# A change to a kernel

A Trainium2 kernel in Tile for eight cores. Each change is traced through the code before it is run; then its result is given, and at the end why.

## The inputs

From the reference program:

~~~python
kernel_name = 'mk_seq_postln_d1_jaxref_r4_69a562'
_drawn_inputs = setup_float32
def setup_float32(seed: int=0):
    np.random.seed(seed)
    _w = jnp.asarray
    def _L0_attn_setup():
        import jax, jax.numpy as jnp
        import numpy as np
        B, L, D = (2, 512, 256)
        H, HD = (16, 64)
        LD = 64
        key = jax.random.key(0)
        ks = jax.random.split(key, 6)
        s = lambda fan_in: 1.0 / np.sqrt(fan_in)
        x_bld = jax.random.normal(ks[0], (B, L, D), dtype=jnp.float32)
        Wq = jax.random.normal(ks[1], (D, H, HD), dtype=jnp.float32) * s(D)
        Wkv_down = jax.random.normal(ks[2], (D, LD), dtype=jnp.float32) * s(D)
        Wk_up = jax.random.normal(ks[3], (LD, H, HD), dtype=jnp.float32) * s(LD)
        Wv_up = jax.random.normal(ks[4], (LD, H, HD), dtype=jnp.float32) * s(LD)
        Wout = jax.random.normal(ks[5], (H, HD, D), dtype=jnp.float32) * s(H * HD)
        return {'x_bld': x_bld, 'Wq': Wq, 'Wkv_down': Wkv_down, 'Wk_up': Wk_up, 'Wv_up': Wv_up, 'Wout': Wout}
    _L0_attn_in = _L0_attn_setup()
    def _L0_ffn_setup():
        import math
        import jax, jax.numpy as jnp
        import numpy as np
        CAPACITY_FACTOR = 1.25
        key = jax.random.key(0)
        ks = jax.random.split(key, 5)
        B, S, H, F, E = (4, 1024, 256, 256, 32)
        scale_in = 1.0 / math.sqrt(H)
        scale_mid = 1.0 / math.sqrt(F)
        return {'x': jax.random.normal(ks[0], (B, S, H), dtype=jnp.float32), 'w_router': jax.random.normal(ks[1], (H, E), dtype=jnp.float32) * scale_in, 'w_gate': jax.random.normal(ks[2], (E, H, F), dtype=jnp.float32) * scale_in, 'w_up': jax.random.normal(ks[3], (E, H, F), dtype=jnp.float32) * scale_in, 'w_down': jax.random.normal(ks[4], (E, F, H), dtype=jnp.float32) * scale_mid}
    _L0_ffn_in = _L0_ffn_setup()
    _d = {'L0_attn_x_bld': _L0_attn_in['x_bld'], 'L0_attn_Wq': _L0_attn_in['Wq'], 'L0_attn_Wkv_down': _L0_attn_in['Wkv_down'], 'L0_attn_Wk_up': _L0_attn_in['Wk_up'], 'L0_attn_Wv_up': _L0_attn_in['Wv_up'], 'L0_attn_Wout': _L0_attn_in['Wout'], 'L0_ffn_w_router': _L0_ffn_in['w_router'], 'L0_ffn_w_gate': _L0_ffn_in['w_gate'], 'L0_ffn_w_up': _L0_ffn_in['w_up'], 'L0_ffn_w_down': _L0_ffn_in['w_down']}
    _x0 = _d['L0_attn_x_bld']
    _d['L0_attn_x_bld'] = jax.random.normal(jax.random.fold_in(jax.random.key(0), 1), (8, 1024, 256), dtype=_x0.dtype)
    del _x0
    return _d
def setup_float32(seed=0):
    import zlib
    import numpy as np
    out = dict(_drawn_inputs(seed))
    spreads = {}
    factors = {}
    for name, (base, spread) in spreads.items():
        noise = np.random.default_rng([zlib.crc32(name.encode()), seed]).standard_normal(out[name].shape)
        drawn = base * np.exp(spread * noise) if base else spread * noise
        out[name] = jnp.asarray(drawn.astype(out[name].dtype))
    for name, factor in factors.items():
        out[name] = (out[name] * factor).astype(out[name].dtype)
    return out
def setup_inputs():
    return {k: jnp.asarray(v).astype(jnp.bfloat16) for k, v in setup_float32(0).items()}
~~~

## The kernel

This version passes the check below.

~~~python
from collections import deque
import numpy as np
import concourse.bass as bass
import concourse.tile as tile
from concourse.libnrt import get_dma_mask_from_physical, logical_to_physical_core_id
from concourse.replica_groups import CoreAddress
from concourse import mybir
BF = mybir.dt.bfloat16
F16 = mybir.dt.float16
F32 = mybir.dt.float32
I32 = mybir.dt.int32
U32 = mybir.dt.uint32
ACT = mybir.ActivationFunctionType
ALU = mybir.AluOpType
AX = mybir.AxisListType
L, D, H, LD, E, F = 1024, 256, 16, 64, 32, 256
NP = H // 2
CAP = 320
S = 32
NJ = E * S // 128
EPS = 1e-5
GROUPS = [(0, 3), (3, 3), (6, 2)]
ALLC = [list(range(8))]
def input_shard_spec():
    return {"L0_attn_x_bld": (("core_a", "core_b", "hbm"), None, None)}
def kernel(tc, ins, outs):
    nc = tc.nc
    x = ins["L0_attn_x_bld"]
    Wq, Wkvd, Wku, Wvu, Wo = (ins["L0_attn_" + n] for n in ("Wq", "Wkv_down", "Wk_up", "Wv_up", "Wout"))
    Wr, Wg, Wu, Wd = (ins["L0_ffn_w_" + n] for n in ("router", "gate", "up", "down"))
    out = outs[0]
    with (
        tc.sbuf_pool(name="const", bufs=1) as cp,
        tc.sbuf_pool(name="work", bufs=2) as wp,
        tc.sbuf_pool(name="pp", bufs=10) as pp,
        tc.tile_pool(name="dram", bufs=1, space=bass.MemoryType.DRAM) as dp,
        tc.tile_pool(name="ps_s", bufs=5, space=bass.MemoryType.PSUM) as ps_s,
        tc.tile_pool(name="ps_y", bufs=1, space=bass.MemoryType.PSUM) as ps_y,
        tc.tile_pool(name="ps_m", bufs=2, space=bass.MemoryType.PSUM) as ps_m,
    ):
        xv = x[0].rearrange("(t p) d -> p t d", p=128)
        xt = [cp.tile([128, n, D], BF, name=f"xt{g}") for g, (_, n) in enumerate(GROUPS)]
        wqv = Wq.rearrange("(k p) h e -> p k (h e)", p=128)
        wqa = cp.tile([128, 2, 128], BF, name="wqa")
        wqb = cp.tile([128, 2, 384], BF, name="wqb")
        wqc = cp.tile([128, 2, 512], BF, name="wqc")
        wku = cp.tile([64, H * LD], BF, name="wku")
        wkv1 = cp.tile([128, 2, 64], BF, name="wkv1")
        wvu = cp.tile([64, H * LD], BF, name="wvu")
        wo = cp.tile([128, NP, D], BF, name="wo", tag="r")
        wr = cp.tile([128, 2, E], BF, name="wr")
        nc.sync.dma_start(xt[0][:], xv[:, 0:3, :])
        nc.scalar.dma_start(wqa[:], wqv[:, :, 0:128])
        nc.scalar.dma_start(wku[:], Wku.rearrange("c h e -> c (h e)"))
        nc.sync.dma_start(wkv1[:], Wkvd.rearrange("(k p) c -> p k c", p=128))
        nc.sync.dma_start(xt[1][:], xv[:, 3:6, :])
        nc.scalar.dma_start(wqb[:], wqv[:, :, 128:512])
        nc.sync.dma_start(xt[2][:], xv[:, 6:8, :])
        nc.sync.dma_start(wqc[:], wqv[:, :, 512:1024])
        nc.sync.dma_start(wvu[:], Wvu.rearrange("c h e -> c (h e)"))
        nc.sync.dma_start(wo[:], Wo.rearrange("(a b) e o -> (b e) a o", b=2))
        nc.sync.dma_start(wr[:], Wr.rearrange("(k p) e -> p k e", p=128))
        def wqs(p, k):
            if p == 0:
                return wqa[:, k, :]
            if p < 4:
                return wqb[:, k, (p - 1) * 128 : p * 128]
            return wqc[:, k, (p - 4) * 128 : (p - 3) * 128]
        ident = cp.tile([128, 128], BF, name="ident")
        nc.gpsimd.memset(ident[:], 0.0)
        nc.gpsimd.affine_select(ident[:], ident[:], [[-1, 128]], ALU.not_equal, 1.0, base=0, channel_multiplier=1)
        bd = cp.tile([128, NP, 128], BF, name="bd", tag="bd")
        nc.gpsimd.memset(bd[:], 0.0)
        wvT = cp.tile([128, NP, 128], BF, name="wvT")
        nc.gpsimd.memset(wvT[:], 0.0)
        tri = cp.tile([128, 128], BF, name="tri")
        nc.gpsimd.memset(tri[:], 1.0)
        nc.gpsimd.affine_select(tri[:], tri[:], [[1, 128]], ALU.is_gt, 0.0, base=0, channel_multiplier=-1)
        ones = cp.tile([128, 128], BF, name="ones")
        nc.gpsimd.memset(ones[:], 1.0)
        iot = cp.tile([128, E * S], F16, name="iot")
        nc.gpsimd.iota(iot[:], [[1, E * S]], base=0, channel_multiplier=0, allow_small_or_imprecise_dtypes=True)
        iof = cp.tile([128, E], F32, name="iof")
        nc.gpsimd.iota(iof[:], [[1, E]], base=0, channel_multiplier=0, allow_small_or_imprecise_dtypes=True)
        one0 = cp.tile([16, 128], F32, name="one0")
        nc.gpsimd.memset(one0[:], 0.0)
        nc.gpsimd.memset(one0[0:1, :], 1.0)
        zt = cp.tile([128, 1, D], BF, name="zt")
        nc.gpsimd.memset(zt[:], 0.0)
        wgu = cp.tile([128, E, 2, 2 * F], BF, name="wgu")
        wd = cp.tile([128, E, 2, D], BF, name="wd")
        xs = [dp.tile([E * S, D], BF, name=f"xs{g}") for g in range(2)]
        ys = [dp.tile([E * S, D], BF, name=f"ys{g}") for g in range(2)]
        for c in range(0, E, 4):
            nc.sync.dma_start(wgu[:, c : c + 4, :, 0:F], Wg[c : c + 4].rearrange("e (k p) f -> p e k f", p=128))
            nc.sync.dma_start(wgu[:, c : c + 4, :, F : 2 * F], Wu[c : c + 4].rearrange("e (k p) f -> p e k f", p=128))
            nc.sync.dma_start(wd[:, c : c + 4], Wd[c : c + 4].rearrange("e (k p) f -> p e k f", p=128))
            if c in (4, 8):
                nc.sync.dma_start(xs[c // 4 - 1][:].rearrange("(a p) d -> p a d", p=128), zt[:].broadcast_to([128, NJ, D]))
        pid = nc.sync.partition_id()
        below = nc.inline_tensor(np.tril(np.ones((8, 8), np.float32), -1), name="below_tab")
        rmask = cp.tile([16, 8], F32, name="rmask")
        nc.sync.dma_start(rmask[:], below[bass.ds(pid, 1), :].broadcast_to([16, 8]))
        load = {"a": 0.0, "v": 0.0}
        def vcopy(o, i):
            nc.vector.tensor_copy(o, i)
        def acopy(o, i):
            nc.scalar.activation(o, i, ACT.Copy)
        def evac(o, i):
            cols = int(np.prod(i.shape[1:]))
            a, v = cols / 1.2 + 51, cols / 0.96 + 65
            if load["a"] + a < load["v"] + v:
                load["a"] += a
                acopy(o, i)
            else:
                load["v"] += v
                vcopy(o, i)
        wkvd = cp.tile([128, 2, 128], BF, name="wkvd")
        xT = [cp.tile([128, 2, n * 128], BF, name=f"xT{g}") for g, (_, n) in enumerate(GROUPS)]
        latT = [cp.tile([128, n * 128], BF, name=f"latT{g}") for g, (_, n) in enumerate(GROUPS)]
        lat = [cp.tile([128, n, LD + 1], BF, name=f"lat{g}") for g, (_, n) in enumerate(GROUPS)]
        tile_of = {}
        for g, (t0, n) in enumerate(GROUPS):
            for t in range(n):
                tile_of[t0 + t] = (g, t)
        def prep_x(g, cpy):
            n = GROUPS[g][1]
            pt = ps_m.tile([128, 2, n * 128], BF, name="pxt", tag="m")
            for t in range(n):
                for k in range(2):
                    nc.tensor.transpose(pt[:, k, t * 128 : t * 128 + 128], xt[g][:, t, k * 128 : k * 128 + 128], ident[:])
            cpy(xT[g][:], pt[:])
        def prep_lat(g, cpy):
            n = GROUPS[g][1]
            pl = ps_m.tile([128, n * 128], F32, name="pl", tag="m")
            for k in range(2):
                nc.tensor.matmul(pl[:], wkvd[:, k, :], xT[g][:, k, :], start=k == 0, stop=k == 1)
            cpy(latT[g][:], pl[:])
            nc.vector.memset(lat[g][:, :, LD : LD + 1], 1.0)
            pn = ps_m.tile([128, n, LD], F32, name="pn", tag="m")
            for t in range(n):
                for k in range(2):
                    nc.tensor.matmul(pn[:, t, :], xT[g][:, k, t * 128 : t * 128 + 128], wkvd[:, k, 0:LD], start=k == 0, stop=k == 1)
            vcopy(lat[g][:, :, 0:LD], pn[:])
        wqT = cp.tile([128, NP, 256], BF, name="wqT", tag="wqT")
        wqf = [cp.tile([128, 2, 128], BF, name=f"wqf{p}") for p in range(NP)]
        def blockdiag(dst, src):
            pv = ps_m.tile([128, NP, 64], BF, name="pv", tag="m")
            for p in range(NP):
                nc.tensor.transpose(pv[:, p, :], src[:, p * 128 : p * 128 + 128], ident[0:64, 0:64])
            vcopy(dst[0:64, :, 0:64], pv[0:64])
            vcopy(dst[64:128, :, 64:128], pv[64:128])
        def fold_t(p0, p1, cpy):
            pq = ps_m.tile([128, p1 - p0, 256], BF, name="pq", tag="m")
            for p in range(p0, p1):
                for k in range(2):
                    nc.tensor.transpose(pq[:, p - p0, k * 128 : k * 128 + 128], wqs(p, k), ident[:])
            cpy(wqT[:, p0:p1, :], pq[:])
        def fold_q(p, cpy):
            pw = ps_m.tile([128, 2, 128], F32, name="pw", tag="m")
            for k in range(2):
                nc.tensor.matmul(pw[:, k, :], wqT[:, p, k * 128 : k * 128 + 128], bd[:, p, :], start=True, stop=True)
            cpy(wqf[p][:], pw[:])
        w2 = cp.tile([128, NP, D], BF, name="w2")
        def fold_out(p):
            pw = ps_m.tile([128, 2, D], F32, name="pw2", tag="m")
            for j in range(2):
                nc.tensor.matmul(pw[:, j, :], wvT[:, p + j, :], wo[:, p + j, :], start=True, stop=True)
            vcopy(w2[:, p : p + 2, :], pw[:])
        qTs = {}
        def proj(g, p):
            W = GROUPS[g][1] * 128
            pq = ps_m.tile([128, W], F32, name="pqp", tag="m")
            for k in range(2):
                nc.tensor.matmul(pq[:], wqf[p][:, k, :], xT[g][:, k, :], start=k == 0, stop=k == 1)
            qT = wp.tile([128, W], BF, name="qT", tag="qT", bufs=4)
            evac(qT[:], pq[:])
            qTs[g, p] = qT
        yns = [cp.tile([128, n, H * LD], BF, name=f"yn{g}", tag=f"yn{g % 2}") for g, (_, n) in enumerate(GROUPS)]
        rcs = cp.tile([128, len(GROUPS), NP, 6], F32, name="rcs")
        pys = {}
        def score(batch):
            tiles = []
            for segs in batch:
                ss = [ps_s.tile([128, 512], F32, name="s", tag="s") for _ in range(2)]
                for g, p, kt, q0, nq, o in segs:
                    kg, kk = tile_of[kt]
                    for h in range(2):
                        nc.tensor.matmul(
                            ss[h][:, o * 128 : (o + nq) * 128],
                            latT[kg][64 * h : 64 * h + 64, kk * 128 : kk * 128 + 128],
                            qTs[g, p][64 * h : 64 * h + 64, q0 * 128 : (q0 + nq) * 128],
                            start=True,
                            stop=True,
                        )
                tiles.append(ss)
            res = []
            for segs, ss in zip(batch, tiles):
                w = (segs[-1][5] + segs[-1][4]) * 128
                pts = []
                for h in range(2):
                    pt = pp.tile([128, 512], BF, name="pt", tag="p")
                    load["a"] += w / 1.2 + 51
                    nc.scalar.activation(pt[:, 0:w], ss[h][:, 0:w], ACT.Exp, scale=0.125)
                    dg = [o for g, p, kt, q0, nq, o in segs if kt == GROUPS[g][0] + q0]
                    while dg:
                        m = 1
                        while m < len(dg) and dg[m] == dg[0] + m:
                            m += 1
                        v = pt[:, dg[0] * 128 : (dg[0] + m) * 128].rearrange("p (m q) -> p m q", m=m)
                        nc.gpsimd.affine_select(v, v, [[0, m], [1, 128]], ALU.is_ge, 0.0, base=0, channel_multiplier=-1)
                        dg = dg[m:]
                    pts.append(pt)
                res.append((segs, pts))
            return res
        def pv_parts(batch):
            parts = []
            for segs, pts in batch:
                for sg in segs:
                    if not parts or parts[-1][0] != sg[:2]:
                        parts.append((sg[:2], []))
                    parts[-1][1].append((sg, pts))
            return parts
        def pv(part):
            (g, p), items = part
            t0, n = GROUPS[g]
            first = (g, p) not in pys
            if first:
                pys[g, p] = ps_y.tile([128, n, 2, LD + 1], F32, name="py", tag="y")
            py = pys[g, p]
            for (_, _, kt, q0, nq, o), pts in items:
                kg, kk = tile_of[kt]
                for h in range(2):
                    for qt in range(q0, q0 + nq):
                        nc.tensor.matmul(
                            py[:, qt, h, :],
                            pts[h][:, (o + qt - q0) * 128 : (o + qt - q0 + 1) * 128],
                            lat[kg][:, kk, :],
                            start=first,
                            stop=kt == max(0, t0 + qt - 1),
                            skip_group_check=True,
                        )
                        first = False
            sg = items[-1][0]
            if (g, p, sg[2], sg[3] + sg[4] - 1) in lastb:
                rc = rcs[:, g, p, 0 : 2 * n].rearrange("p (q h o) -> p q h o", h=2, o=1)
                nc.vector.reciprocal(rc, py[:, :, :, LD : LD + 1])
                nc.vector.tensor_tensor(
                    yns[g][:, :, p * 128 : p * 128 + 128].rearrange("p q (h c) -> p q h c", h=2),
                    py[:, :, :, 0:LD],
                    rc.broadcast_to([128, n, 2, LD]),
                    ALU.mult,
                )
                load["v"] += 102 + n * 128 / 0.96 + 70
                return p == NP - 1
            return False
        def rsqrt(var, n, tag):
            ve = wp.tile([128, n], F32, name="ve", tag=tag + "ve")
            nc.vector.tensor_scalar(ve[:], var, EPS, None, ALU.add)
            ti = wp.tile([128, n], I32, name="ti", tag=tag + "ti")
            nc.vector.tensor_scalar(ti[:], ve[:].bitcast(I32), 1, None, ALU.arith_shift_right)
            y = wp.tile([128, n], F32, name="y", tag=tag + "y")
            nc.vector.tensor_scalar(y[:].bitcast(I32), ti[:], -1.0, float(0x5F3759DF), ALU.mult, ALU.add)
            for _ in range(2):
                a = wp.tile([128, n], F32, name="a", tag=tag + "a")
                nc.vector.tensor_tensor(a[:], y[:], y[:], ALU.mult)
                nc.vector.scalar_tensor_tensor(a[:], a[:], -0.5, ve[:], ALU.mult, ALU.mult)
                y2 = wp.tile([128, n], F32, name="y2", tag=tag + "y")
                nc.vector.scalar_tensor_tensor(y2[:], a[:], 1.5, y[:], ALU.add, ALU.mult)
                y = y2
            return y
        def layernorm(r, n, o, tag):
            st = wp.tile([128, n, 6], F32, name="st", tag=tag + "st")
            mv = wp.tile([128, n, 2], F32, name="mv", tag=tag + "mv")
            for t in range(n):
                nc.vector.bn_stats(st[:, t, :], r[:, t, :])
                nc.vector.bn_aggr(mv[:, t, :], st[:, t, :])
            rs = rsqrt(mv[:, :, 1], n, tag)
            for t in range(n):
                nc.vector.tensor_scalar(o[:, t, :], r[:, t, :], mv[:, t, 0:1], rs[:, t : t + 1], ALU.subtract, ALU.mult)
        st_ = {}
        state = {"hold": 0, "tail": False}
        def post(g, tail):
            t0, n = GROUPS[g]
            c1 = acopy if tail else evac
            r = cp.tile([128, n, D], F32, name=f"r{g}", tag="r")
            for t in range(n):
                pyt = ps_m.tile([128, NP, 128], BF, name="pyt", tag="m")
                for p in range(NP):
                    nc.tensor.transpose(pyt[:, p, :], yns[g][:, t, p * 128 : p * 128 + 128], ident[:])
                yT = wp.tile([128, NP, 128], BF, name="yT", tag="yT")
                c1(yT[:], pyt[:])
                yield 520
                po = ps_m.tile([128, D], F32, name="po", tag="m")
                for p in range(NP):
                    nc.tensor.matmul(po[:], yT[:, p, :], w2[:, p, :], start=p == 0, stop=p == NP - 1)
                nc.vector.tensor_tensor(r[:, t, :], po[:], xt[g][:, t, :], ALU.add)
                yield 1050
            x1 = cp.tile([128, n, D], BF, name=f"x1{g}")
            layernorm(r, n, x1, "l1")
            yield -4
            x1T = cp.tile([128, 2, n * 128], BF, name=f"x1T{g}", tag="x1T")
            px = ps_m.tile([128, 2, n * 128], BF, name="px", tag="m")
            for t in range(n):
                for k in range(2):
                    nc.tensor.transpose(px[:, k, t * 128 : t * 128 + 128], x1[:, t, k * 128 : k * 128 + 128], ident[:])
            c1(x1T[:], px[:])
            yield 390
            pl = ps_m.tile([128, n, E], F32, name="plg", tag="m")
            for t in range(n):
                for k in range(2):
                    nc.tensor.matmul(pl[:, t, :], x1T[:, k, t * 128 : t * 128 + 128], wr[:, k, :], start=k == 0, stop=k == 1)
            lg = wp.tile([128, n, E], F32, name="lg", tag="lg")
            vcopy(lg[:], pl[:])
            mx = wp.tile([128, n, 8], F32, name="mx", tag="mx")
            ix = wp.tile([128, n, 8], U32, name="ix", tag="ix")
            for t in range(n):
                nc.vector.max(mx[:, t, :], lg[:, t, :])
                nc.vector.max_index(ix[:, t, :], mx[:, t, :], lg[:, t, :])
            ixf = wp.tile([128, n, 1], F32, name="ixf", tag="ixf")
            vcopy(ixf[:], ix[:, :, 0:1])
            oh = cp.tile([128, n, E], BF, name=f"oh{g}")
            nc.vector.tensor_tensor(
                oh[:], iof[:].unsqueeze(1).broadcast_to([128, n, E]), ixf[:].broadcast_to([128, n, E]), ALU.is_equal
            )
            yield -3
            pr = ps_m.tile([128, n + 1, E], F32, name="pr", tag="m")
            for t in range(n):
                for u in range(t):
                    nc.tensor.matmul(pr[:, t, :], ones[:], oh[:, u, :], start=u == 0, stop=False)
                nc.tensor.matmul(pr[:, t, :], tri[:], oh[:, t, :], start=t == 0, stop=True)
            for t in range(n):
                nc.tensor.matmul(pr[:, n, :], ones[:], oh[:, t, :], start=t == 0, stop=t == n - 1)
            cnt = cp.tile([128, E], F32, name=f"cnt{g}")
            vcopy(cnt[:], pr[:, n, :])
            tmp = wp.tile([128, n, E], F32, name="tmp", tag="tmp")
            nc.vector.tensor_tensor(tmp[:], pr[:, 0:n, :], oh[:], ALU.mult)
            rk = cp.tile([128, n, 1], F32, name=f"rk{g}")
            nc.vector.tensor_reduce(rk[:], tmp[:], AX.X, ALU.add)
            big = wp.tile([128, n, 1], F32, name="big", tag="big")
            nc.vector.tensor_scalar(big[:], rk[:], float(S), 1.0e6, ALU.is_ge, ALU.mult)
            nc.vector.tensor_tensor(big[:], big[:], rk[:], ALU.add)
            slf = cp.tile([128, n, 1], F32, name=f"slf{g}")
            nc.vector.scalar_tensor_tensor(slf[:], ixf[:], float(S), big[:], ALU.mult, ALU.add)
            lm = wp.tile([128, n, E], F32, name="lm", tag="lm")
            nc.vector.tensor_tensor(lm[:], lg[:], mx[:, :, 0:1].broadcast_to([128, n, E]), ALU.subtract)
            le = wp.tile([128, n, E], F32, name="le", tag="le")
            nc.scalar.activation(le[:], lm[:], ACT.Exp)
            st_[g] = dict(x1=x1, oh=oh, cnt=cnt, rk=rk, slf=slf, le=le)
        def gate(g):
            n = GROUPS[g][1]
            gs = wp.tile([128, n, 1], F32, name="gs", tag="gs")
            nc.vector.tensor_reduce(gs[:], st_[g]["le"][:], AX.X, ALU.add)
            gt = cp.tile([128, n, 1], F32, name=f"gt{g}")
            nc.vector.reciprocal(gt[:], gs[:])
            st_[g]["gt"] = gt
        def ffn(xsT, yl):
            def up(j):
                if state["tail"]:
                    pg = ps_s.tile([128, 512], F32, name="pg", tag="s")
                else:
                    pg = ps_m.tile([128, 512], F32, name="pg", tag="m")
                for k in range(2):
                    for i in range(4):
                        nc.tensor.matmul(
                            pg[32 * i : 32 * i + 32, :],
                            xsT[:, k, j * 128 + i * S : j * 128 + (i + 1) * S],
                            wgu[:, 4 * j + i, k, :],
                            start=k == 0,
                            stop=k == 1,
                            skip_group_check=True,
                            tile_position=(0, 32 * i),
                        )
                th = wp.tile([128, F], BF, name="th", tag="th")
                load["a"] += 270
                load["v"] += 670
                nc.scalar.activation(th[:], pg[:, 0:F], ACT.Tanh, scale=0.5)
                sg = wp.tile([128, F], BF, name="sg", tag="sg")
                nc.vector.scalar_tensor_tensor(sg[:], th[:], 1.0, pg[:, 0:F], ALU.add, ALU.mult)
                h = wp.tile([128, F], BF, name="h", tag="h", bufs=4)
                nc.vector.scalar_tensor_tensor(h[:], sg[:], 0.5, pg[:, F : 2 * F], ALU.mult, ALU.mult)
                return h
            def tr(j, h):
                ph = ps_m.tile([128, 2, 128], BF, name="ph", tag="m")
                for f in range(2):
                    nc.tensor.transpose(ph[:, f, :], h[:, f * 128 : f * 128 + 128], ident[:])
                hT = wp.tile([128, 2, 128], BF, name="hT", tag="hT", bufs=3)
                (acopy if state["tail"] else evac)(hT[:], ph[:])
                return hT
            def down(j, hT):
                pd = ps_m.tile([128, D], F32, name="pd", tag="m")
                for f in range(2):
                    for i in range(4):
                        nc.tensor.matmul(
                            pd[32 * i : 32 * i + 32, :],
                            hT[:, f, i * S : i * S + S],
                            wd[:, 4 * j + i, f, :],
                            start=f == 0,
                            stop=f == 1,
                            skip_group_check=True,
                            tile_position=(0, 32 * i),
                        )
                (evac if not state["tail"] else acopy if j % 2 else vcopy)(yl[:, j, :], pd[:])
            hs, hTs = {}, {}
            for j in range(NJ + 4):
                if j < NJ:
                    hs[j] = up(j)
                if 0 <= j - 4 < NJ:
                    down(j - 4, hTs.pop(j - 4))
                yield 900
                if 0 <= j - 2 < NJ:
                    hTs[j - 2] = tr(j - 2, hs.pop(j - 2))
                    yield 150
        def moe_dma(g):
            n = GROUPS[g][1]
            x1, slf = st_[g]["x1"], st_[g]["slf"]
            sl = cp.tile([128, n], U32, name=f"sl{g}")
            vcopy(sl[:], slf[:, :, 0])
            gate(g)
            yield -1
            prev = []
            for t in range(n):
                sc = nc.gpsimd.indirect_dma_start(
                    out=xs[g][:],
                    out_offset=bass.IndirectOffsetOnAxis(ap=sl[:, t : t + 1], axis=0),
                    in_=x1[:, t, :],
                    in_offset=None,
                    bounds_check=E * S - 1,
                    oob_is_err=False,
                )
                for a in prev:
                    tc.declare_no_dep(sc.ins, a.ins, reason="distinct rows")
                prev.append(sc)
                yield -1
            xsl = cp.tile([128, NJ, D], BF, name=f"xsl{g}", tag="xsl")
            ld = nc.sync.dma_start(xsl[:], xs[g][:].rearrange("(a p) d -> p a d", p=128))
            for a in prev:
                tc.add_manual_dep(
                    ld.ins, a.ins.name, mybir.DependencyInfo(mybir.DependencyClass.Sync, mybir.DependencyReason.DATA), reason="scattered rows"
                )
            yield -6
            xsT = cp.tile([128, 2, E * S], BF, name=f"xsT{g}", tag="xsT")
            for a in range(0, NJ, 4):
                pz = ps_m.tile([128, 2, 512], BF, name="pz", tag="m")
                for i in range(4):
                    for k in range(2):
                        nc.tensor.transpose(pz[:, k, i * 128 : i * 128 + 128], xsl[:, a + i, k * 128 : k * 128 + 128], ident[:])
                evac(xsT[:, :, a * 128 : a * 128 + 512], pz[:])
                yield 520
            yl = cp.tile([128, NJ, D], BF, name=f"yl{g}", tag="yl")
            yield from ffn(xsT, yl)
            nc.sync.dma_start(ys[g][:].rearrange("(a p) d -> p a d", p=128), yl[:])
            og = cp.tile([128, n, D], BF, name=f"og{g}")
            nc.vector.memset(og[:], 0.0)
            yield -6
            for t in range(n):
                nc.gpsimd.indirect_dma_start(
                    out=og[:, t, :],
                    out_offset=None,
                    in_=ys[g][:],
                    in_offset=bass.IndirectOffsetOnAxis(ap=sl[:, t : t + 1], axis=0),
                    bounds_check=E * S - 1,
                    oob_is_err=False,
                )
            st_[g]["og"] = [og[:, t, :] for t in range(n)]
        def moe_pe(g):
            n = GROUPS[g][1]
            x1, slf = st_[g]["x1"], st_[g]["slf"]
            P = cp.tile([128, n, E * S], BF, name="P", tag="wqT")
            for t in range(n):
                nc.vector.tensor_scalar(P[:, t, :], iot[:], slf[:, t, :], None, ALU.is_equal)
            xsT = cp.tile([128, 2, E * S], BF, name="xsTp", tag="xsT")
            for c in range(2):
                for k in range(2):
                    px = ps_s.tile([128, 512], F32, name="pxs", tag="s")
                    for t in range(n):
                        nc.tensor.matmul(
                            px[:], x1[:, t, k * 128 : k * 128 + 128], P[:, t, c * 512 : c * 512 + 512], start=t == 0, stop=t == n - 1
                        )
                    (vcopy, acopy)[k](xsT[:, k, c * 512 : c * 512 + 512], px[:])
            PT = cp.tile([128, NJ, n * 128], BF, name="PT", tag="bd")
            for c in range(0, NJ, 4):
                pz = ps_m.tile([128, 4, n * 128], BF, name="pzt", tag="m")
                for j in range(4):
                    for t in range(n):
                        nc.tensor.transpose(pz[:, j, t * 128 : t * 128 + 128], P[:, t, (c + j) * 128 : (c + j + 1) * 128], ident[:])
                (vcopy, acopy)[c // 4](PT[:, c : c + 4, :], pz[:])
            yl = cp.tile([128, NJ, D], BF, name="ylp", tag="yl")
            for _ in ffn(xsT, yl):
                pass
            gate(g)
            po = ps_m.tile([128, n, D], F32, name="pog", tag="m")
            for t in range(n):
                for j in range(NJ):
                    nc.tensor.matmul(
                        po[:, t, :], PT[:, j, t * 128 : t * 128 + 128], yl[:, j, :], start=j == 0, stop=j == NJ - 1, skip_group_check=True
                    )
            st_[g]["og"] = [po[:, t, :] for t in range(n)]
        prep_x(0, vcopy)
        vcopy(wkvd[:, :, 0:64], wkv1[:])
        vcopy(wkvd[:, :, 64:128], wkv1[:])
        blockdiag(bd, wku)
        fold_t(0, 1, acopy)
        prep_lat(0, acopy)
        fold_q(0, vcopy)
        fold_t(1, 4, acopy)
        proj(0, 0)
        fold_q(1, vcopy)
        def setup():
            prep_x(1, evac)
            yield 400
            prep_lat(1, evac)
            yield 600
            prep_x(2, evac)
            yield 300
            prep_lat(2, evac)
            yield 400
            blockdiag(wvT, wvu)
            yield 300
            for p in range(0, NP, 2):
                fold_out(p)
                yield 280
        blocks, lastb = [], set()
        for g, (t0, n) in enumerate(GROUPS):
            for p in range(NP):
                blocks += [(g, p, t0 + q, q) for q in range(n)]
                blocks += [(g, p, kt, q) for kt in range(t0 + n) for q in range(max(0, kt - t0 + 1), n)]
                lastb.add(blocks[-1])
        t0s = [t0 for t0, _ in GROUPS]
        steps = []
        for i in range(0, len(blocks), 4):
            segs = []
            for o, (g, p, kt, q) in enumerate(blocks[i : i + 4]):
                if segs and segs[-1][:3] == (g, p, kt) and segs[-1][3] + segs[-1][4] == q and kt != t0s[g] + segs[-1][3]:
                    segs[-1] = segs[-1][:4] + (segs[-1][4] + 1, segs[-1][5])
                else:
                    segs.append((g, p, kt, q, 1, o))
            steps.append(segs)
        order = [(g, p) for g in range(len(GROUPS)) for p in range(NP)]
        need = {}
        for i, segs in enumerate(steps):
            for sg in segs:
                need.setdefault(sg[:2], i // 2)
        bg = deque([setup()])
        def run_bg():
            if state["hold"] > 0:
                state["hold"] -= 1
                return
            while bg:
                try:
                    c = next(bg[0])
                except StopIteration:
                    bg.popleft()
                    continue
                if c < 0:
                    state["hold"] = -c
                return
        done = []
        nproj, nfold = 2, 2
        proj(0, 1)
        ordered = tc.manual_schedule(engines={mybir.EngineType.PE, mybir.EngineType.Activation})
        ordered.__enter__()
        for b in range(len(steps) // 2 + 1):
            batch = steps[2 * b : 2 * b + 2]
            lo = max(0, 2 * b - 3)
            hi = max(0, 2 * b - 1) if batch else len(steps)
            parts = deque(pv_parts(done[lo:hi]))
            jobs = []
            while nfold < NP and need[order[nfold]] <= b + 2:
                jobs.append((fold_q, (nfold, evac)))
                nfold += 1
            if b == 0:
                jobs.append((fold_t, (4, 8, evac)))
            while nproj < len(order) and need[order[nproj]] <= b + 1:
                jobs.append((proj, order[nproj]))
                nproj += 1
            nfill = max(0, 3 - len(jobs))
            def do_part():
                part = parts.popleft()
                if pv(part) and part[0][0] < 2:
                    bg.append(post(part[0][0], False))
                    bg.append(moe_dma(part[0][0]))
            def do_job():
                nonlocal nfill
                if jobs:
                    f, a = jobs.pop(0)
                    f(*a)
                elif nfill:
                    nfill -= 1
                    run_bg()
            if len(parts) > 1:
                do_part()
            if batch:
                done += score(batch)
            do_job()
            while parts:
                do_part()
                do_job()
            while jobs or nfill:
                do_job()
        ordered.__exit__(None, None, None)
        state["tail"] = True
        while 1 not in st_:
            for _ in bg.popleft():
                pass
        for _ in post(2, True):
            pass
        fos = []
        def accept(g, thr):
            n = GROUPS[g][1]
            d = st_[g]
            tmp = wp.tile([128, n, E], F32, name="tmp2", tag="tmp")
            nc.vector.tensor_tensor(tmp[:], d["oh"][:], thr[:].unsqueeze(1).broadcast_to([128, n, E]), ALU.mult)
            th = wp.tile([128, n, 1], F32, name="tht", tag="tht")
            nc.vector.tensor_reduce(th[:], tmp[:], AX.X, ALU.add)
            ac = cp.tile([128, n, 1], F32, name=f"ac{g}")
            nc.vector.tensor_tensor(ac[:], d["rk"][:], th[:], ALU.is_lt)
            nc.vector.tensor_tensor(ac[:], ac[:], d["gt"][:], ALU.mult)
            nc.vector.tensor_tensor(d["x1"][:], d["x1"][:], d["x1"][:], ALU.add)
            d["ac"] = ac
        def finalize(g):
            t0, n = GROUPS[g]
            d = st_[g]
            r2 = cp.tile([128, n, D], F32, name="r2", tag="r")
            for t in range(n):
                nc.vector.scalar_tensor_tensor(r2[:, t, :], d["og"][t], d["ac"][:, t, :], d["x1"][:, t, :], ALU.mult, ALU.add)
            fo = cp.tile([128, n, D], BF, name=f"fo{g}", tag=("xsl", "yn1", "yn0")[g])
            layernorm(r2, n, fo, "l2")
            nc.sync.dma_start(out[0].rearrange("(t p) d -> p t d", p=128)[:, t0 : t0 + n, :], fo[:])
            fos.append(fo)
        def send(cc):
            for arm in tc.SwitchCoreId([mybir.EngineType.Pool, mybir.EngineType.SP], n=128):
                me = arm.logical % 8
                phys = [logical_to_physical_core_id(arm.logical - me + r, arm.node_id_4) for r in range(8)]
                masks = [get_dma_mask_from_physical(phys[r], phys[0]) for r in range(8)]
                dst = CoreAddress.from_physical(phys[0])
                if me == 0:
                    cc.wait_entry_barrier(synchronizes=[])
                for g, (t0, n) in enumerate(GROUPS):
                    if me == 0:
                        cc.wait_inc(cc.sems[g], sum(m.bit_count() for m in masks[1:]), acquire=[allos[g][:]])
                        for r in range(1, 8):
                            nc.sync.dma_start(
                                out[r].rearrange("(t p) d -> p t d", p=128)[:, t0 : t0 + n, :],
                                allos[g][r].rearrange("p (t d) -> p t d", t=n),
                            )
                    else:
                        cc.remote_dma(
                            allos[g][me],
                            fos[g][:].rearrange("p t d -> p (t d)"),
                            remote_sem=cc.sems[g],
                            pid=dst.pnc,
                            routing_id=dst.rid,
                            dma_engine_mask=masks[me],
                        )
        mine = cp.tile([16, E], F32, name="mine")
        nc.vector.tensor_tensor(mine[:], st_[0]["cnt"][0:16, :], st_[1]["cnt"][0:16, :], ALU.add)
        nc.vector.tensor_tensor(mine[:], mine[:], st_[2]["cnt"][0:16, :], ALU.add)
        every = cp.tile([16, 8, E], F32, name="every")
        allos = [dp.tile([8, 128, n * D], BF, name=f"allo{g}") for g, (_, n) in enumerate(GROUPS)]
        with tc.collective(replica_groups=ALLC, shared_outs=[every[:]] + [a[:] for a in allos], sems=4) as cc:
            inc = cc.remote_dma_broadcast_einops(every[:], mine[:], remote_sem=cc.sems[3], repeat="R p f -> S p R f")
            cc.wait_inc(cc.sems[3], inc, acquire=[every[:]])
            for b in bg:
                for _ in b:
                    pass
            ev = wp.tile([16, 8, E], F32, name="ev", tag="ev")
            nc.vector.tensor_tensor(ev[:], every[:], rmask[:].unsqueeze(2).broadcast_to([16, 8, E]), ALU.mult)
            off = wp.tile([16, E], F32, name="off", tag="off")
            nc.vector.tensor_reduce(off[:], ev[:].rearrange("p r e -> p e r"), AX.X, ALU.add)
            po = ps_m.tile([128, E], F32, name="pof", tag="m")
            nc.tensor.matmul(po[:], one0[:], off[:], start=True, stop=True)
            thr = [cp.tile([128, E], F32, name=f"thr{g}") for g in range(3)]
            nc.vector.tensor_scalar(thr[0][:], po[:], -1.0, float(CAP), ALU.mult, ALU.add)
            for g in range(2):
                nc.vector.tensor_tensor(thr[g + 1][:], thr[g][:], st_[g]["cnt"][:], ALU.subtract)
                accept(g, thr[g])
                finalize(g)
            moe_pe(2)
            accept(2, thr[2])
            finalize(2)
            send(cc)
~~~

## The check

Each version is built for the chip and then run in the instruction-level simulator with its race detector on. The run must end, and the outputs must be finite and agree with the reference within bounds. A version can fail by a data race, a semaphore race, a deadlock, NaN or inf, wrong values, a read of memory that it has not written, or a refusal by the build. The simulator fills memory that was never written with NaN and refuses most reads of bytes that still belong to an earlier tile. Tile gives a tile its slot at its first write; tiles of one tag take their slots in the order in which the code first writes them, while other ready work may be reordered; a deadlock over slots is found when the kernel is built.

## Change 1, to the kernel above

~~~diff
--- before.py
+++ after.py
@@ -244,13 +244,14 @@
             sg = items[-1][0]
             if (g, p, sg[2], sg[3] + sg[4] - 1) in lastb:
                 rc = rcs[:, g, p, 0 : 2 * n].rearrange("p (q h o) -> p q h o", h=2, o=1)
-                nc.vector.reciprocal(rc, py[:, :, :, LD : LD + 1])
-                nc.vector.tensor_tensor(
-                    yns[g][:, :, p * 128 : p * 128 + 128].rearrange("p q (h c) -> p q h c", h=2),
-                    py[:, :, :, 0:LD],
-                    rc.broadcast_to([128, n, 2, LD]),
-                    ALU.mult,
-                )
+                with tc.high_priority():
+                    nc.vector.reciprocal(rc, py[:, :, :, LD : LD + 1])
+                    nc.vector.tensor_tensor(
+                        yns[g][:, :, p * 128 : p * 128 + 128].rearrange("p q (h c) -> p q h c", h=2),
+                        py[:, :, :, 0:LD],
+                        rc.broadcast_to([128, n, 2, LD]),
+                        ALU.mult,
+                    )
                 load["v"] += 102 + n * 128 / 0.96 + 70
                 return p == NP - 1
             return False
@@ -354,7 +355,7 @@
             gt = cp.tile([128, n, 1], F32, name=f"gt{g}")
             nc.vector.reciprocal(gt[:], gs[:])
             st_[g]["gt"] = gt
-        def ffn(xsT, yl):
+        def ffn(xsT, yl, silu=False):
             def up(j):
                 if state["tail"]:
                     pg = ps_s.tile([128, 512], F32, name="pg", tag="s")
@@ -371,14 +372,18 @@
                             skip_group_check=True,
                             tile_position=(0, 32 * i),
                         )
-                th = wp.tile([128, F], BF, name="th", tag="th")
                 load["a"] += 270
                 load["v"] += 670
-                nc.scalar.activation(th[:], pg[:, 0:F], ACT.Tanh, scale=0.5)
-                sg = wp.tile([128, F], BF, name="sg", tag="sg")
-                nc.vector.scalar_tensor_tensor(sg[:], th[:], 1.0, pg[:, 0:F], ALU.add, ALU.mult)
+                th = wp.tile([128, F], BF, name="th", tag="th")
                 h = wp.tile([128, F], BF, name="h", tag="h", bufs=4)
-                nc.vector.scalar_tensor_tensor(h[:], sg[:], 0.5, pg[:, F : 2 * F], ALU.mult, ALU.mult)
+                if silu:
+                    nc.scalar.activation(th[:], pg[:, 0:F], ACT.Silu)
+                    nc.vector.tensor_tensor(h[:], th[:], pg[:, F : 2 * F], ALU.mult)
+                else:
+                    nc.scalar.activation(th[:], pg[:, 0:F], ACT.Tanh, scale=0.5)
+                    sg = wp.tile([128, F], BF, name="sg", tag="sg")
+                    nc.vector.scalar_tensor_tensor(sg[:], th[:], 1.0, pg[:, 0:F], ALU.add, ALU.mult)
+                    nc.vector.scalar_tensor_tensor(h[:], sg[:], 0.5, pg[:, F : 2 * F], ALU.mult, ALU.mult)
                 return h
             def tr(j, h):
                 ph = ps_m.tile([128, 2, 128], BF, name="ph", tag="m")
@@ -486,7 +491,7 @@
                         nc.tensor.transpose(pz[:, j, t * 128 : t * 128 + 128], P[:, t, (c + j) * 128 : (c + j + 1) * 128], ident[:])
                 (vcopy, acopy)[c // 4](PT[:, c : c + 4, :], pz[:])
             yl = cp.tile([128, NJ, D], BF, name="ylp", tag="yl")
-            for _ in ffn(xsT, yl):
+            for _ in ffn(xsT, yl, True):
                 pass
             gate(g)
             po = ps_m.tile([128, n, D], F32, name="pog", tag="m")
@@ -578,7 +583,7 @@
             def do_part():
                 part = parts.popleft()
                 if pv(part) and part[0][0] < 2:
-                    bg.append(post(part[0][0], False))
+                    (bg.appendleft if part[0][0] else bg.append)(post(part[0][0], False))
                     bg.append(moe_dma(part[0][0]))
             def do_job():
                 nonlocal nfill
~~~

### Trace

1. The hunks, in order.
   - `pv`: the reciprocal into `rcs` and the multiply into `yns[g]`, both VectorE reads of `py` (tag "y", one slot), go inside `tc.high_priority()`. Operands are unchanged.
   - `ffn` gains `silu=False`.
   - `up`: the `th` and `h` tile calls come first. With `silu`, `ACT.Silu` writes `th` and one `tensor_tensor` writes `h`; tag "sg" is unused there.
   - `moe_pe` passes `True`, so this affects group 2 only.
   - `do_part`: for group 1, `post(1)` is put at the left of `bg`; `moe_dma(1)` is still appended at the right.

2. Priority. Does raising the two instructions break a dependency? They read `py`, which the matmuls write, and `rc`, which the reciprocal writes; these accesses remain tracked. `ordered` fixes only PE and Activation, so VectorE may be reordered among ready work.
   For `yns[2]`, tag "yn0", the first write needs the release of `yn0`, whose readers are the transposes in `post(0)`. Priority cannot make that slot ready sooner, and the order of first writes in the tag stays yn0, yn2, fo2. Whether `high_priority` has any further effect inside `manual_schedule` is not printed.

3. Silu arithmetic. The old branch gives (tanh(g/2)+1)·g·0.5·u, and (tanh(g/2)+1)/2 is sigmoid(g), so it equals g·sigmoid(g)·u. The new branch gives Silu(g)·u, with no factor of two lost. `th` is bf16 [128,256] in both branches, with the rounding of one intermediate, as `sg` had.

4. Legality of the new operands. `nc.vector.tensor_tensor(h[:], th[:], pg[:, F : 2 * F], ALU.mult)` has one SBUF and one PSUM input; the Trainium skill's PSUM page permits at most one tensor input from PSUM on VectorE. The output is bf16 in SBUF. Both operands start at partition 0. `Silu` is among the activation functions the ScalarE page lists, and that page states that a pass inserts a table load before an activation that needs one. `th` is written before it is read, and `h` takes its slot at its own write, so moving the tile calls changes no slot order. `pg` is still released after its last VectorE read.

5. The queue change needs the state of `bg` when group 1 ends. Blocks per head pair: group 0 has 3+3=6, group 1 has 3+12=15, group 2 has 2+13=15. Over eight pairs that is 48, 120 and 120, so 288 blocks, 72 steps and 36 batches. Group 0 ends at step 12 and group 1 at step 42. The pv work lags by up to three steps, so `post(0)` is queued around batch 7 and `post(1)` around batch 22.

6. Could `post(1)` overtake an unfinished `post(0)`? That would be serious, since r0 and r1 share tag "r" with one slot. Each batch drains three jobs or fills (`nfill = max(0, 3 - len(jobs))`). `setup` has nine yields. Batches 0 to 7 hold 24 places against roughly 14 jobs, so `setup` is about finished there. `post(0)` has six tile yields, then -4, 390 and -3: nine yields plus seven held calls, 16. Batches 8 to 21 hold 42 places less about 10 projections, about 32. So `post(0)` finishes with about 16 calls over, and `st_[0]` exists. The margin is far more than a few calls, so the overtaking does not happen.

7. What does `post(1)` then interrupt? `moe_dma(0)` uses two calls for the gate, six for three scatters, seven for the load with its hold, two for the transposes, then `ffn` with twelve 900 yields and eight 150 yields. After about 16 calls it stands near the start of `ffn`. The suspended generator keeps its locals (`hs`, `hTs`, `xsT`, `yl`). Are slots held over the interruption that `post(1)` wants?
   - `up`, `tr` and `down` each consume their "m" tile before a yield, so both ps_m slots can be freed.
   - Kept over a yield, among tiles whose tag the groups share, are h (4 slots), hT (3), xsT, yl and xsl; `post` uses none of these tags.
   - `post` uses r, x1T, yT, lg, mx, ix, ixf, tmp, big, lm, le and l1*; r0 and x1T0 had their last reads inside `post(0)`.
   No circular wait between the two is found.

8. The PE and Activation order is fixed here. `post(1)` first transposes `yns[1]`, which the last normalisation, just emitted, writes. PE waits on VectorE; that VectorE pair waits on matmuls earlier in PE order. The ACT `Exp` into `le` waits on `lm`, whose inputs come from earlier PE and VectorE work. No instruction waits on a later one of the fixed queues. A leftover `state["hold"]` from `moe_dma(0)` only delays the start.

9. The tail. Remaining places from batch 22: about 45 less some 8 projections, 37. `post(1)` uses 16 and leaves about 21, where the rest of `moe_dma(0)` needs 20 or more. So `moe_dma(0)` may still be suspended when `while 1 not in st_` is tested. Formerly reaching `st_[1]` forced it to finish first; now `post(2, True)` may be emitted ahead of its remainder. Does something depend on the old order?
   - `le` has two slots: le0 slot A, le1 B, le2 A. le2 needs `gate(0)` emitted, which step 7 places at the beginning of `moe_dma(0)`, long done. `gate(1)` holds only B, and `post(2)` does not need B.
   - r2 and x1T2 need r1 and x1T1, last read in `post(1)`, which has finished or is popped from the left by the while loop.
   - `for b in bg` inside the collective then runs the remainder of `moe_dma(0)` and after it `moe_dma(1)`, so both `og` entries exist before `finalize`.

10. One-slot tags in that remainder: xsT0 then xsT1 then xsTp, yl0 then yl1 then ylp, xsl0 then xsl1 then fo0. `bg` still holds `moe_dma(0)` left of `moe_dma(1)`, and `finalize(0)` and `moe_pe(2)` follow, so first writes keep this order. A resumed `up` sees `state["tail"]` true and takes `pg` from ps_s, tag "s", whose score tiles were all read in the loop. `hs` entries made earlier live in SBUF, so the mixture does not matter.

11. Data of group 1: `x1` is doubled in place by `accept(1, ...)`; the scatter reading `x1[:, t, :]` is emitted earlier by the bg loop and is tracked. `cnt` of all groups exists before `mine`. Semaphores and `send` are unaltered.

12. Weighing. No certain fault appears. The riskiest new access is r1 in `post(1)` at the front of `bg`; the line `yield -3` and what follows in `post(0)` are passed well before batch 22 by the count of `nfill`, which closes it. Remaining doubt lies in a slot cycle under the fixed PE and Activation order, and in the builder's handling of `high_priority` and `Silu`, which the printed lines do not show. The forecast is a pass.

Verdict before the run: it passes the check (chance of passing: 83 in 100).

### Result

The version passed the check.

## Why change 1 passed

A near version deadlocked:

~~~text
concourse.bass_interp.DeadlockException: Deadlock detected!
Tile r0_770 (needed by I-800, InstTensorTensor from kernel.py::298) is waiting for a slot of tag 'r' of pool 'const' (bufs=1); all of that tag's slots are held by wo_123.
Tile pyt_867 (needed by I-868, InstMatmult from kernel.py::291) is waiting for a slot of tag 'm' of pool 'ps_m' (bufs=2); all of that tag's slots are held by po_791, po_857.
If the tiles on a line above must be live at the same time, raise bufs= for their tag or give some of them another tag.
Core 0, ins I-869, InstMatmult from kernel.py::291 deadlocked waiting for instruction I-868, InstMatmult from kernel.py::291 to start in instruction I-869
[cut]
~~~

From that version to this one:

~~~diff
--- before.py
+++ after.py
@@ -584,5 +584,5 @@
                 part = parts.popleft()
                 if pv(part) and part[0][0] < 2:
-                    bg.appendleft(post(part[0][0], False))
+                    (bg.appendleft if part[0][0] else bg.append)(post(part[0][0], False))
                     bg.append(moe_dma(part[0][0]))
             def do_job():
~~~

The change could most easily have broken in which generator `run_bg` resumes first. `wo` and `r0` share tag "r" of pool `const`, one slot, so `r0` must wait for the last `fold_out`, which is in `setup()`.

Recounting `nfill`, batches 3 to 6 give 1, 2, 2 and 2 fills, seven in all. `post(0)` is created at the start of batch 7, when `setup()` has made seven of nine yields; `fold_out(4)` and `fold_out(6)` remain. `(bg.appendleft if part[0][0] else bg.append)` sends group 0 to the right, so batch 7's first two fills emit both before `post(0)` starts.

The near version put `post(0)` on the left. Its message fits: `r0_770` waits for the slot held by `wo_123`; `po_791` and `po_857` hold both "m" slots, since the add that reads `po` needs `r0`; `pyt_867` then blocks PE. `run_bg` resumes only `bg[0]`, so the two fold-outs are emitted after it and sit behind it in the manual PE order; the message does not name them.

For group 1 the left is safe. `post(0)` finishes before batch 22, so `r0` can be released for `r1`. The rule, from code and message: in a fixed PE order, a one-slot tag's last reader on PE must precede any PE work that cannot run until the slot is free, be it directly or, as `pyt_867` here, through other slots.

On a chip. No chip run of this version is shown, and a pass in the simulator leaves that open.

The trace in hindsight. The forecast was right. Step 6 decided it: `post(0)` ends before `post(1)` is queued. It names only "r0 and r1 share tag "r"", although `wo` has that tag too, so the reason group 0 must stay on the right is missed.

False counts:
- Step 5: "Group 0 ends at step 12 and group 1 at step 42"; the last blocks, 47 and 167, lie in steps 11 and 41.
- Step 6: "Each batch drains three jobs or fills"; batch 0 drains four jobs, so batches 0 to 7 hold 25 places and 15 jobs, not 24 and 14. "about 10 projections, about 32"; it is 8 and 34. "about 16 calls over"; 19.
- Step 9: "some 8 projections, 37"; 6 and 39. "leaves about 21"; 23.

Steps 7 and 9 hold: two `up` calls precede the interruption, and of `moe_dma(0)` only the gathers remain for the tail. The pass settles the slot-cycle doubt and that the build accepts `high_priority` and `Silu`.

To carry over. When background generators are requeued under a manual PE order, list every tile of each one-slot tag, early weights included, and count which generator still owes the last read when the new one starts.
